# A change to a kernel

A Trainium2 kernel in Tile. Each change is traced through the code before it is run; then its result is given, and at the end why.

## The inputs

The reference program's inputs, by name, type and shape:

~~~text
L0_attn_X: float32 [1, 1024, 256]
L0_attn_ln_w: float32 [256]
L0_attn_ln_b: float32 [256]
L0_attn_W_in: float32 [256, 768]
L0_attn_W_out: float32 [256, 256]
L0_ffn_Wg: float32 [8, 256, 256]
L0_ffn_Wu: float32 [8, 256, 256]
L0_ffn_Wd: float32 [8, 256, 256]
L0_ffn_Ga: float32 [2, 256, 64]
L0_ffn_Gb: float32 [2, 64, 256]
L0_ffn_Ua: float32 [2, 256, 64]
L0_ffn_Ub: float32 [2, 64, 256]
L0_ffn_Da: float32 [2, 256, 64]
L0_ffn_Db: float32 [2, 64, 256]
L0_ffn_Wr: float32 [256, 8]
L0_ffn_temperature: float32 [1]
L1_attn_Wq: float32 [256, 2048]
L1_attn_Wk: float32 [256, 2048]
L1_attn_Wv: float32 [256, 2048]
L1_attn_Wb: float32 [256, 16]
L1_attn_bb: float32 [16]
L1_attn_Wg: float32 [256, 2048]
L1_attn_Wo: float32 [2048, 256]
L1_attn_qconv_w: float32 [2048, 4]
L1_attn_qconv_b: float32 [2048]
L1_attn_kconv_w: float32 [2048, 4]
L1_attn_kconv_b: float32 [2048]
L1_attn_qn_w: float32 [128]
L1_attn_qn_b: float32 [128]
L1_attn_kn_w: float32 [128]
L1_attn_kn_b: float32 [128]
L1_ffn_gate_weight: float32 [16, 256]
L1_ffn_gate_up_weights: float32 [16, 352, 256]
L1_ffn_down_weights: float32 [16, 256, 176]
L1_ffn_shared_gate_up: float32 [704, 256]
L1_ffn_shared_down: float32 [256, 352]
~~~

## The kernel

This version passes the check below. Parts that the changes do not touch are left out, as marked.

~~~python
import math
from contextlib import ExitStack
import concourse.bass as bass
import concourse.tile as tile
from concourse import mybir
from concourse.masks import make_identity
from concourse._compat import with_exitstack
F32, I32, U32 = mybir.dt.float32, mybir.dt.int32, mybir.dt.uint32
AF = mybir.ActivationFunctionType
ALU = mybir.AluOpType
AX = mybir.AxisListType
PSUM = bass.MemoryType.PSUM
P = 128
T = 1024
TT = T // P
HALF = 512
D = 256
KC = D // P
EPS = 1e-5
H = 16
DH = 16
SLOT = 32
ROT = DH // 2
DK = 128
HG = 2
E0, F0, R0, NL = 8, 256, 64, 2
E1, F1, TOP1 = 16, 176, 4
FS = 2 * F1
SP1 = 14
CP, CT = 112, 3
CAP = CP * CT
SLOTS = SP1 * T
SPARE = 16 * T
FD = FS + (E1 - SP1) * F1
FG1 = 4
UNITS = ((0, 2), (2, 2), (4, 4))
L1F = [(lo, min(FG1 * P, FD - lo)) for lo in range(0, FD, FG1 * P)]
FT = F1 - P
UP = 64
GW = 2 * P + UP + FT
SW = KC * GW + 2 * D
S3 = 3
XW, XID, XR = D, D + SP1, D + 16
G_CENTER = 1.0 / math.e
G_LOWER = 0.5 - math.log(4.0 / 3.0)
G_UPPER = 0.5
C_LNW, C_LNB, C_QCW, C_KCW, C_QCB, C_KCB, C_QNW, C_QNB, C_KNW, C_KNB, C_ALL = (
    0, 2, 4, 68, 132, 148, 164, 165, 166, 167, 168,
)
class Net:
    def __init__(self, ctx, tc, a, out):
        self.tc, self.nc, self.a, self.out = tc, tc.nc, a, out
        nc = self.nc
        self.const = ctx.enter_context(tc.tile_pool(name="const", bufs=1))
        self.keep = ctx.enter_context(tc.tile_pool(name="keep", bufs=1))
        self.wpool = ctx.enter_context(tc.tile_pool(name="wts", bufs=2))
        self.small = ctx.enter_context(tc.tile_pool(name="small", bufs=4))
        self.row = ctx.enter_context(tc.tile_pool(name="row", bufs=3))
        self.dram = ctx.enter_context(tc.tile_pool(name="dram", bufs=1, space=bass.MemoryType.DRAM))
        self.x = self.keep.tile([P, TT, D], F32, name="x")
        self.acc = self.keep.tile([P, TT, D], F32, name="acc")
        self.hT = self.keep.tile([P, KC, T], F32, name="hT")
        xin = a["x"].rearrange("(t p) d -> p t d", p=P)
        def load_x(i):
            nc.sync.dma_start(out=self.x[:, 2 * i : 2 * i + 2, :], in_=xin[:, 2 * i : 2 * i + 2, :])
        self.load_x = load_x
        self.cp = self.const.tile([P, C_ALL], F32, name="cp")
# ... lines 68 to 70 left out
        self.ident = self.const.tile([P, P], F32, name="ident")
        make_identity(nc, self.ident)
        self.nhalf = self.const.tile([P, TT], F32, name="nhalf")
        nc.gpsimd.memset(self.nhalf, -0.5)
        self.mv0 = self.const.tile([P, TT, 2], F32, name="mv0")
        self.mvs = self.const.tile([P, 3, TT, 2], F32, name="mvs")
        self.rss = self.const.tile([P, 3, TT], F32, name="rss")
        self.norms = [0] * (TT // 2)
        self.rs0 = self.const.tile([P, TT], F32, name="rs0")
# ... lines 80 to 84 left out
        with tc.tile_pool(name="late", reuse_waits="tile", bufs=1) as late:
            self.w_out = late.tile([P, KC, D], F32, name="w_out")
            self.oT = late.tile([P, H * SLOT // P, T], F32, name="oT")
            with tc.tile_pool(name="awts", reuse_waits="tile", bufs=1) as aw:
                self.w_in = aw.tile([P, KC, 3 * D], F32, name="w_in")
                self.rope = aw.tile([P, TT, 3, ROT], F32, name="rope")
                nc.sync.dma_start(out=self.w_in, in_=a["w_in"].rearrange("(k p) f -> p k f", p=P))
                nc.sync.dma_start(out=self.rope, in_=a["rope"].rearrange("(t p) j c -> p t j c", p=P))
                self.low = aw.tile([NL * R0, 6, D], F32, name="low")
                self.attention0()
            self.experts0()
        with tc.tile_pool(name="route", reuse_waits="tile", bufs=1) as self.route:
# ... lines 97 to 106 left out
        for _ in range(2):
# ... lines 108 to 112 left out
    def load_next(self, after=None):
# ... lines 114 to 117 left out
        w = self.wpool.tile([P, 3 * FG1 * D], F32, tag="w", name=f"w_{kind}_{g}")
        def put(at, n, *shape):
            v = w[:, at : at + n]
            if len(shape) == 2:
                return v.rearrange("p (a b) -> p a b", a=shape[0])
            return v.rearrange("p (a b c) -> p a b c", a=shape[0], b=shape[1])
# ... lines 124 to 162 left out
    def scales(self, srcs):
        nc = self.nc
        n = len(srcs)
        mv = self.small.tile([P, n, 2], F32, tag="mv", name="mv")
        for i, src in enumerate(srcs):
            st = self.small.tile([P, 6], F32, tag="st", name="st")
            nc.vector.bn_stats(st, src)
            nc.vector.bn_aggr(mv[:, i, :], st)
        ve, rs, nb = (self.small.tile([P, n], F32, tag=t, name=t) for t in ("ve", "rs", "nb"))
# ... lines 172 to 175 left out
    def pair(self, v, tp):
        return [v[:, 2 * tp + i, :] for i in range(2)]
    def pinned(self, ins):
        return self.tc.keep_in_program_order(ins)
    def turning(self, ps, tp, acc=None):
        nc, pinned = self.nc, self.pinned
        xs, accs = self.pair(self.x, tp), self.pair(self.acc, tp)
        def small(tag, *shape):
            return self.small.tile([P, 2, *shape], F32, tag=tag, name=tag)
        def stats(mv, i, src):
            st = self.small.tile([P, 6], F32, tag="st", name="st")
            pinned(nc.vector.bn_stats(st, src))
            pinned(nc.vector.bn_aggr(mv[:, i, :], st))
        def scale(mv, rs):
            ve = small("ve")
            pinned(nc.vector.tensor_scalar(ve, mv[:, :, 1], EPS, None, ALU.add))
            nc.gpsimd.tensor_tensor(rs, ve, self.nhalf[:, 0:2], ALU.pow)
        n = self.norms[tp]
# ... lines 194 to 202 left out
        yield
        mv2, rs2 = small("mv", 2), small("rs")
        for i, x in enumerate(xs):
            pinned(nc.vector.scalar_tensor_tensor(x, accs[i], rs[:, i : i + 1], x, ALU.mult, ALU.add))
            yield
            stats(mv2, i, x)
            yield
        scale(mv2, rs2)
        yield
        nb = small("nb")
        pinned(nc.vector.scalar_tensor_tensor(nb, mv2[:, :, 0], -1.0, rs2, ALU.mult, ALU.mult))
        yield
        if n == 2:
            h = self.hrow[:, 2 * tp : 2 * tp + 2, 0:D]
        else:
            h = self.row.tile([P, 2, D], F32, tag="h2", name="h")
        for i, x in enumerate(xs):
            nc.scalar.activation(
                h[:, i, :], x, AF.Identity, scale=rs2[:, i : i + 1], bias=nb[:, i : i + 1]
            )
        ps = (yield) or ps
        self.turn(ps, h, tp)
        yield
    SCALED, NORMED, PIECES = 5, 10, 12
    def turn(self, ps, h, tp):
        nc = self.nc
        pt = ps.tile([P, KC, 2, P], F32, tag="b1", name="pt")
        for i in range(2):
            for k in range(KC):
                nc.tensor.transpose(pt[:, k, i, :], h[:, i, k * P : (k + 1) * P], self.ident)
        nc.scalar.copy(
            self.hT[:, :, 2 * tp * P : (2 * tp + 2) * P], pt.rearrange("p k i t -> p k (i t)")
        )
    def turn_over(self, ps, tts):
        def take(t, n):
            for _ in range(n):
                next(t)
        t = self.turning(ps, tts[0] // 2)
        if tts[0] // 2 % 2 == 0:
            take(t, self.SCALED)
            self.first_pair = t
            return
        first = self.first_pair
        take(first, self.NORMED - self.SCALED)
        take(t, self.SCALED)
        take(first, self.PIECES - self.NORMED)
        take(t, self.PIECES - self.SCALED)
        for t in (first, t):
            self.todo.extend([None, None, lambda ps, t=t: t.send(ps)])
    def shifted(self):
        nc = self.nc
        lost = self.small.tile([P, 3, TT], F32, tag="lost", bufs=1, name="lost")
        shift = self.small.tile([P, TT], F32, tag="shift", bufs=1, name="shift")
        nc.gpsimd.tensor_tensor(lost, self.mvs[:, :, :, 0], self.rss, ALU.mult)
        nc.gpsimd.tensor_tensor(shift, lost[:, 0, :], lost[:, 1, :], ALU.add)
        nc.gpsimd.tensor_tensor(shift, shift, lost[:, 2, :], ALU.add)
        nc.gpsimd.tensor_scalar(shift, shift, -1.0, None, ALU.mult)
        for tt in range(TT):
            x = self.x[:, tt, :]
            self.pinned(nc.scalar.activation(x, x, AF.Identity, bias=shift[:, tt : tt + 1]))
    def catch_up(self, ps, n):
        while self.todo and n > 0:
            step = self.todo.pop(0)
            if step is not None:
                step(ps)
            n -= 1
    def turn_out(self, ps, tts):
        nc = self.nc
        rs, nb = self.scales([self.acc[:, tt, :] for tt in tts])
        outv = self.out.rearrange("(t p) d -> p t d", p=P)
        for i, tt in enumerate(tts):
            x, acc = self.x[:, tt, :], self.acc[:, tt, :]
            nc.scalar.activation(
                acc, acc, AF.Identity, scale=rs[:, i : i + 1], bias=nb[:, i : i + 1]
            )
            nc.vector.tensor_tensor(x, x, acc, ALU.add)
            nc.sync.dma_start(out=outv[:, tt, :], in_=x)
    def merged(self, ps):
        nc = self.nc
        views = self.loaded[0]
        for e in range(NL):
            r = slice(e * R0, (e + 1) * R0)
            for i in range(3):
                pl = ps.tile([P, KC, D], F32, tag="b1", name="pl")
# ... lines 287 to 294 left out
    def normed0(self, tts):
# ... lines 296 to 298 left out
        for i, tt in enumerate(tts):
            st = self.small.tile([P, 6], F32, tag="st", name="st")
            nc.vector.bn_stats(st, self.x[:, tt, :])
            nc.vector.bn_aggr(mv[:, i, :], st)
        ve, rsx = (self.small.tile([P, n], F32, tag=t, name=t) for t in ("ve0", "rsx0"))
# ... lines 304 to 306 left out
        for i, tt in enumerate(tts):
            xn = self.row0.tile([P, D], F32, tag="h", bufs=6, name="xn")
# ... lines 309 to 313 left out
    def normed_by_channel(self, tt, xn, ps):
        nc = self.nc
        pt = ps.tile([P, KC, P], F32, tag="b1", name="pt")
        for k in range(KC):
            nc.tensor.transpose(pt[:, k, :], xn[:, k * P : (k + 1) * P], self.ident)
        for k in range(KC):
            nc.scalar.activation(
                self.hT[:, k, tt * P : (tt + 1) * P], pt[:, k, :], AF.Identity,
                scale=self.cp[:, C_LNW + k : C_LNW + k + 1],
                bias=self.cp[:, C_LNB + k : C_LNB + k + 1],
            )
    def project0(self, tt, ps, qk, va, rotate):
        nc = self.nc
        pq = ps.tile([P, 2 * D], F32, tag="b1", name="pq")
        pv = ps.tile([P, D], F32, tag="b1", name="pv")
# ... lines 329 to 336 left out
        ra = self.row0.tile([P, 2 * H, ROT], F32, tag="ra", bufs=2, name="ra")
        rb = self.row0.tile([P, 2 * H, ROT], F32, tag="rb", bufs=2, name="rb")
# ... lines 339 to 343 left out
        if rotate is not nc.vector:
            turn = self.row0.tile([P, 2 * H, ROT], F32, tag="rc", bufs=2, name="rc")
# ... lines 346 to 352 left out
    def attention0(self):
        nc, tc = self.nc, self.tc
        G = P // SLOT
        NG = H // G
        QT = TT // 2
        with ExitStack() as ctx:
            self.row0 = ctx.enter_context(tc.tile_pool(name="a_row", reuse_waits="tile", bufs=2))
            big = ctx.enter_context(tc.tile_pool(name="a_big", reuse_waits="tile", bufs=1))
            qkp = ctx.enter_context(tc.tile_pool(name="a_qk", reuse_waits="tile", bufs=2))
            pp = ctx.enter_context(tc.tile_pool(name="a_p", reuse_waits="tile", bufs=6))
            ps = ctx.enter_context(tc.tile_pool(name="a_ps", reuse_waits="tile", bufs=7, space=PSUM))
            pso = ctx.enter_context(tc.tile_pool(name="a_pso", reuse_waits="tile", bufs=1, space=PSUM))
            qk = big.tile([P, TT, 2, H, SLOT], F32, name="qk")
            va = big.tile([P, TT, H, SLOT], F32, name="va")
            oT = self.oT
            kT = big.tile([P, NG, T], F32, name="kT")
# ... lines 369 to 373 left out
            def turned(dst, g, j, hf):
                pt = ps.tile([P, QT, P], F32, tag="b1", name="pt")
                for i in range(QT):
                    s = qk[:, hf * QT + i, j, g * G : (g + 1) * G, :].rearrange("p h c -> p (h c)")
                    nc.tensor.transpose(pt[:, i, :], s, self.ident)
                nc.scalar.copy(dst, pt.rearrange("p a b -> p (a b)"))
            def rows(j):
                return slice(j * SLOT, (j + 1) * SLOT)
            def half(hf):
                return slice(hf * HALF, (hf + 1) * HALF)
# ... lines 384 to 386 left out
            def unsigned(n):
                qh, g = steps[n]
                raws[n] = qkp.tile([P, HALF], F32, tag="qT", bufs=2, name=f"qT_{qh}_{g}")
                turned(raws[n], g, 0, qh)
            def signed(n):
                qh, g = steps[n]
                ready[qh, g] = qkp.tile([P, HALF], F32, tag="qTm", name=f"qTm_{qh}_{g}")
                turned(ready[qh, g], g, 0, qh)
            def largest(first):
# ... lines 396 to 398 left out
                for n, (qh, g) in enumerate(steps):
                    raw = raws.pop(n)
                    pm = self.small.tile([P, QT, G, 2], F32, tag="pm", bufs=2, name="pm")
                    for s, (kh, tt, pair) in enumerate(order):
                        if n == 0 and s == len(order) // 2:
                            turned(kT[:, 0, half(1)], 0, 1, 1)
                        scs = [ps.tile([P, HALF], F32, tag="b1", name="sc") for _ in range(2)]
# ... lines 406 to 435 left out
            def gather(n):
                while sums and n > 0:
                    if len(sums) > 1 and n > 1 and sums[0][0] is sums[1][0]:
                        sums.pop(0)
                        sums.pop(0)[0](slice(0, HALF))
                        n -= 2
                        continue
                    do, c = sums.pop(0)
                    if c is not None:
                        do(c)
                    n -= 1
            def attend(qh, g, alone):
                qm = ready.pop((qh, g))
                po = []
                def summed(st, pe):
                    def do(c):
                        if st == 0:
                            po.append(pso.tile([P, HALF], F32, tag="po", name="po"))
                        for j in range(G):
                            nc.tensor.matmul(
                                po[0][rows(j), c], va[:, st, g * G + j, :], pe[j // 2][:, j % 2, c],
                                start=(st == 0), stop=(st == TT - 1 and c.stop == HALF),
                            )
                        if st == TT - 1 and c.stop == HALF:
                            nc.scalar.copy(oT[:, g, half(qh)], po[0])
# ... lines 461 to 464 left out
                def score(sc, st, j):
                    nc.tensor.matmul(
                        sc, kT[rows(j), g, st * P : (st + 1) * P], qm[rows(j), :],
                        start=True, stop=True,
                    )
                scale = 1.0 / math.sqrt(DH)
                for st in range(TT):
                    pe = {}
                    pairs = list(reversed(range(G // 2)))
                    if alone():
                        scs = []
                        for pair in pairs:
                            pe[pair] = pp.tile([P, 2, HALF], F32, tag="pe", name="pe")
                            for i in range(2):
                                scs.append((pair, i, ps.tile([P, HALF], F32, tag="b1", name="sc")))
# ... lines 480 to 487 left out
                    for pair in pairs:
                        pe[pair] = pp.tile([P, 2, HALF], F32, tag="pe", name="pe")
                        for i in range(2):
                            sc = ps.tile([P, HALF], F32, tag="b1", name="sc")
# ... lines 492 to 500 left out
            def finished_slowly():
                for _ in range(6):
                    yield
                for tp in range(QT // 2):
                    cx = self.row.tile([P, 2, H, DH], F32, tag="h2", name="cx")
# ... lines 506 to 513 left out
                    def acc(i):
                        po = ps.tile([P, D], F32, tag="b1", name="po")
                        projected(2 * tp + i, cT[:, :, i, :], po)
# ... lines 517 to 519 left out
            def by_token(tt, dst, ps):
                pt = ps.tile([P, H, SLOT], F32, tag="b1", name="pt")
                for g in range(NG):
                    nc.tensor.transpose(
                        pt[:, g * G : (g + 1) * G, :].rearrange("p h c -> p (h c)"),
                        oT[:, g, tt * P : (tt + 1) * P], self.ident,
                    )
                rec = self.small.tile([P, H, 1], F32, tag="rec", name="rec")
                self.pinned(nc.vector.reciprocal(rec, pt[:, :, DH : DH + 1]))
                self.pinned(
                    nc.vector.tensor_tensor(dst, pt[:, :, 0:DH], rec.to_broadcast([P, H, DH]), ALU.mult)
                )
            def by_channel(cx, ps):
                cx = cx.rearrange("p i h c -> p i (h c)")
                pc = ps.tile([P, KC, 2, P], F32, tag="b1", name="pc")
                for i in range(2):
                    for k in range(KC):
                        nc.tensor.transpose(pc[:, k, i, :], cx[:, i, k * P : (k + 1) * P], self.ident)
                cT = self.row.tile([P, KC, 2, P], F32, tag="cT", bufs=2, name="cT")
                nc.scalar.copy(cT, pc)
                return cT
            def projected(tt, cT, po):
                for k in range(KC):
                    nc.tensor.matmul(
                        po, cT[:, k, :], self.w_out[:, k, :], start=(k == 0), stop=(k == KC - 1)
                    )
                self.pinned(
                    nc.vector.scalar_tensor_tensor(
                        self.acc[:, tt, :], self.x[:, tt, :], self.rs0[:, tt : tt + 1], po,
                        ALU.mult, ALU.add,
                    )
                )
            def finished(qh):
                tps = range(qh * QT // 2, (qh + 1) * QT // 2)
                cxs = {}
                def one(tp, i, ps):
                    if i == 0:
                        cxs[tp] = self.row.tile([P, 2, H, DH], F32, tag="h2", name="cx")
                    by_token(2 * tp + i, cxs[tp][:, i, :, :], ps)
                def two(tp, ps):
                    cxs[tp] = by_channel(cxs[tp], ps)
                def three(tp, ps):
                    cT = cxs.pop(tp)
                    po = ps.tile([P, 2, D], F32, tag="b1", name="po")
                    for i in range(2):
                        projected(2 * tp + i, cT[:, :, i, :], po[:, i, :])
                    self.turn_over(ps, [2 * tp, 2 * tp + 1])
# ... lines 567 to 579 left out
            def project(tt):
                if tt + 1 < TT:
                    self.normed_by_channel(*xns[tt + 1], ps)
                self.project0(tt, ps, qk, va, nc.vector if tt < 6 else nc.gpsimd)
# ... lines 584 to 586 left out
            def beside():
# ... lines 588 to 596 left out
                ve = self.small.tile([P, TT], F32, tag="ve1", bufs=1, name="ve1")
# ... lines 598 to 602 left out
            def pull():
                nonlocal pulled
                pulled += 1
                return next(ahead)
# ... lines 607 to 627 left out
            for _ in after:
                pass
            self.todo.extend(finished(1))
    def first_k(self, pool, sc, n, k):
        nc = self.nc
        sh = [P, TT, n]
        top = pool.tile([P, TT, 8], F32, name="top8")
        for tt in range(TT):
            nc.vector.max(top[:, tt, :], sc[:, tt, :])
        least = top[:, :, k - 1 : k].to_broadcast(sh)
        within = pool.tile(sh, F32, name="within")
        nc.gpsimd.memset(within, 1.0)
        nc.gpsimd.memset(within[:, :, 0:1], 0.0)
        gt, eq, nth = (pool.tile(sh, F32, name=s) for s in ("gt", "eq", "nth"))
        more = pool.tile([P, TT, 1], F32, name="more")
# ... lines 643 to 653 left out
    def by_token(self, pool, ps, w, n):
        nc = self.nc
        wT = pool.tile([n, T], F32, name="wT")
        for hf in range(2):
            pt = ps.tile([n, 4, P], F32, tag="b1", name="pt")
            for i in range(4):
                nc.tensor.transpose(pt[:, i, :], w[:, hf * 4 + i, :], self.ident)
            nc.scalar.copy(wT[:, hf * HALF : (hf + 1) * HALF], pt.rearrange("n a b -> n (a b)"))
        return wT
    def logits(self, ps, wr, n):
        nc = self.nc
        pl = ps.tile([P, TT, n], F32, tag="b1", name="pl")
        for tt in range(TT):
            for k in range(KC):
                nc.tensor.matmul(
                    pl[:, tt, :], self.hT[:, k, tt * P : (tt + 1) * P], wr[:, k, :],
                    start=(k == 0), stop=(k == KC - 1),
                )
        return pl
    def in_dram(self, name, w, n):
        d = self.dram.tile([n, T], F32, name=name)
        self.nc.sync.dma_start(out=d, in_=w)
        return d
    def gated(self, ps, tmp, wg, wu, mid, m, hf, part=None):
# ... lines 678 to 682 left out
        pg = ps.tile([m, n], F32, tag="b1", name="pg")
        pu = ps.tile([m, n], F32, tag="b1", name="pu")
# ... lines 685 to 687 left out
        sg = tmp.tile([m, n], F32, tag="sg", name="sg")
        nc.scalar.activation(sg, pg, AF.Silu)
        nc.vector.tensor_tensor(mid, sg, pu, ALU.mult)
    def down(self, ps, pieces, first, hf=None, then=None, more=None):
        nc = self.nc
        begin, end = (0, TT) if hf is None else (hf * TT // 2, (hf + 1) * TT // 2)
        units = [list(range(tt, tt + 2)) for tt in range(begin, end, 2)]
        for tts in units:
            po = ps.tile([P, len(tts), D], F32, tag="b1", name="po")
            for i, tt in enumerate(tts):
                at = tt - begin
                for n, (left, right) in enumerate(pieces):
                    nc.tensor.matmul(
                        po[:, i, :], left[:, at * P : (at + 1) * P], right,
                        start=(n == 0), stop=(n == len(pieces) - 1),
                    )
            dst = self.acc[:, tts[0] : tts[-1] + 1, :]
            if more is not None:
                nc.vector.tensor_tensor(dst, more[:, tts[0] : tts[-1] + 1, :], po, ALU.add)
            elif first:
                nc.scalar.copy(dst, po)
            else:
                nc.vector.tensor_tensor(dst, dst, po, ALU.add)
            if then is not None:
                then(ps, tts)
    def experts(self, ps, tmp, midp, groups, route, weigh, then):
        nc = self.nc
        def start(g, tiles, hf):
            mid = midp.tile([P, len(tiles), HALF], F32, tag="mid", name=f"mid_{g}_{hf}")
            return g, tiles, hf, mid
        def gates(half, some=slice(None)):
            g, tiles, hf, mid = half
            for i, (wg, wu, right, m, row) in list(enumerate(tiles))[some]:
                self.gated(ps, tmp, wg, wu, mid[0:m, i, :], m, hf)
                self.catch_up(ps, 2)
                if g > 1:
                    weight(half, i)
        def weight(half, i):
            g, tiles, hf, mid = half
            m, row = tiles[i][3:]
            w = weigh(row, m)
            if w is not None:
                v = mid[0:m, i, :]
                nc.vector.tensor_tensor(v, v, w[0:m, hf * HALF : (hf + 1) * HALF], ALU.mult)
        def down(*parts):
            pieces = [
                (mid[0:m, i, :], right)
                for _, tiles, _, mid in parts
                for i, (wg, wu, right, m, row) in enumerate(tiles)
            ]
            g, _, hf, _ = parts[-1]
            last = g == len(groups) - 1
            self.down(ps, pieces, g == 0, hf, then if last else None)
            if hf == 1:
                self.load_next()
        a, b = groups[0](), groups[1]()
        halves = {}
        for hf in range(2):
            for g, tiles in ((0, a), (1, b)):
                halves[g, hf] = start(g, tiles, hf)
                if (g, hf) == (1, 1):
                    gates(halves[g, hf], slice(0, -2))
                    next(route)
                    gates(halves[g, hf], slice(-2, None))
                else:
                    gates(halves[g, hf])
            self.catch_up(ps, len(self.todo))
            if hf == 0:
                next(route)
        for g in range(2):
            for hf in range(2):
# ... lines 759 to 779 left out
    def experts0(self):
        nc, tc, a = self.nc, self.tc, self.a
        with ExitStack() as ctx:
            one = ctx.enter_context(tc.tile_pool(name="b_one", reuse_waits="tile", bufs=1))
            midp = ctx.enter_context(tc.tile_pool(name="b_mid", reuse_waits="tile", bufs=4))
            tmp = ctx.enter_context(tc.tile_pool(name="b_tmp", reuse_waits="tile", bufs=3))
            wp = ctx.enter_context(tc.tile_pool(name="b_w", reuse_waits="tile", bufs=4))
            ps = ctx.enter_context(tc.tile_pool(name="b_ps", reuse_waits="tile", bufs=8, space=PSUM))
            wr = one.tile([P, KC, E0], F32, name="wr")
            nc.sync.dma_start(out=wr, in_=a["e0_wr"].rearrange("(k p) e -> p k e", p=P))
            temp = one.tile([P, 1], F32, name="temp")
            nc.sync.dma_start(out=temp, in_=a["e0_t"].partition_broadcast(P))
            spreads = {}
            def route():
                w = self.router0(one, ps, wr, temp)
                yield
                spreads["all"] = self.in_dram("w0", self.by_token(one, ps, w, E0), E0)
                yield
            def weigh(row, m):
                if row not in spreads:
                    t = wp.tile([P, T], F32, tag="w", name="w")
                    nc.sync.dma_start(out=t, in_=spreads["all"][row, :].partition_broadcast(P))
                    spreads[row] = t
                return spreads[row]
            def group(g):
                wg, wu, wd = self.loaded.pop(0)
                return [
                    (
                        lambda k, e=e, f=f: wg[:, e * KC + k, f * P : (f + 1) * P],
                        lambda k, e=e, f=f: wu[:, e * KC + k, f * P : (f + 1) * P],
                        wd[:, e * KC + f, :], P, 2 * g + e,
                    )
                    for e in range(2) for f in range(F0 // P)
                ]
            groups = [lambda g=g: group(g) for g in range(E0 // 2)]
            self.experts(ps, tmp, midp, groups, route(), weigh, self.turn_over)
    def router0(self, one, ps, wr, temp):
        nc = self.nc
        sh = [P, TT, E0]
        def new(name, shape=sh):
            return one.tile(shape, F32, name=name)
# ... lines 821 to 835 left out
        def normed(v, s):
            nc.vector.tensor_scalar(s, s, 1e-8, None, ALU.max)
            nc.vector.reciprocal(s, s)
            nc.vector.tensor_tensor(v, v, s.to_broadcast(sh), ALU.mult)
        def total(v, name):
            s = new(name, [P, TT, 1])
            nc.vector.tensor_reduce(s, v, AX.X, ALU.add)
            return s
# ... lines 844 to 848 left out
        some = new("some", [P, TT, 1])
# ... lines 850 to 855 left out
    def attention1(self):
        nc, tc, a = self.nc, self.tc, self.a
        C = P
        NC = T // C
        with ExitStack() as ctx:
            one = ctx.enter_context(tc.tile_pool(name="c_one", reuse_waits="tile", bufs=1))
            sp = ctx.enter_context(tc.tile_pool(name="c_st", reuse_waits="tile", bufs=9))
            ps = ctx.enter_context(tc.tile_pool(name="c_ps", reuse_waits="tile", bufs=4, space=PSUM))
            ps2 = ctx.enter_context(tc.tile_pool(name="c_ps2", reuse_waits="tile", bufs=2, space=PSUM))
            idr = one.tile([P, NC, C], F32, name="idr")
            nc.vector.tensor_copy(idr, self.ident.unsqueeze(1).to_broadcast([P, NC, C]))
            wb = one.tile([P, KC, H], F32, name="wb")
            nc.sync.dma_start(out=wb, in_=a["wb"].rearrange("(k p) h -> p k h", p=P))
            bb = one.tile([H, 1], F32, name="bb")
            nc.sync.dma_start(out=bb, in_=a["bb"].unsqueeze(1))
            btok = one.tile([P, NC, H], F32, name="btok")
            rows = self.dram.tile([2, H, T], F32, name="rows")
            two = ctx.enter_context(tc.tile_pool(name="c_two", reuse_waits="tile", bufs=2))
            beta, decay, begin, prod = (
                two.tile([H, NC, C], F32, tag=t, name=s)
                for t, s in (("y", "beta"), ("qg", "decay"), ("sn", "begin"), ("gate", "prod"))
            )
            def flat(v):
                return v.rearrange("h c t -> h (c t)")
            def shares(hf):
                c = slice(hf * HALF, (hf + 1) * HALF)
                pb = ps.tile([H, HALF], F32, tag="b1", name="pb")
                for k in range(KC):
                    nc.tensor.matmul(
                        pb, wb[:, k, :], self.hT[:, k, c], start=(k == 0), stop=(k == KC - 1)
                    )
                nc.scalar.activation(flat(beta)[:, c], pb, AF.Sigmoid, bias=bb)
            nc.gpsimd.memset(begin, 0.0)
            def decays(hf):
                n = slice(hf * NC // 2, (hf + 1) * NC // 2)
                pt = ps.tile([P, NC // 2, H], F32, tag="b1", name="pt")
# ... lines 892 to 904 left out
            def column(at):
                return self.cp[:, at : at + 1]
            def convolved(h, hh, w, cw, cb, nw, nb, z):
                px = ps2.tile([P, T], F32, tag="x2", name="px")
                y = two.tile([P, T], F32, tag="y", name="y")
                def taps(lo, hi):
                    nc.scalar.activation(
                        y[:, lo:hi], px[:, lo:hi], AF.Identity,
                        scale=column(cw + 4 * h + 3), bias=column(cb + h),
                    )
                    for j in range(1, 4):
                        at = max(lo, j)
                        nc.vector.scalar_tensor_tensor(
                            y[:, at:hi], px[:, at - j : hi - j], column(cw + 4 * h + 3 - j),
                            y[:, at:hi], ALU.mult, ALU.add,
                        )
# ... lines 921 to 936 left out
                st = self.small.tile([P, NC, 6], F32, tag="st8", name="st8")
                for hf in range(2):
                    pt = ps.tile([P, 4, P], F32, tag="b1", name="pt")
# ... lines 940 to 945 left out
                def new(name):
                    return self.small.tile([P, NC], F32, tag=name, name=name)
                d, mean, ve, rs, shift = (new(s) for s in ("d8", "mean8", "ve8", "rs8", "shift8"))
                nc.vector.tensor_tensor(d, st[:, :, 1], st[:, :, 4], ALU.subtract)
                nc.vector.scalar_tensor_tensor(mean, d, -0.5, st[:, :, 1], ALU.mult, ALU.add)
# ... lines 951 to 955 left out
                nc.gpsimd.tensor_tensor(rs, ve, self.nhalf, ALU.pow)
                nc.vector.scalar_tensor_tensor(shift, mean, -1.0, rs, ALU.mult, ALU.mult)
                yield
                sn = two.tile([P, NC, P], F32, tag="sn", name="sn")
                for n in range(NC):
                    nc.scalar.activation(
                        sn[:, n, :], pts[n // 4][:, n % 4, :], AF.Identity,
                        scale=rs[:, n : n + 1], bias=shift[:, n : n + 1],
                    )
                yield
                for hf in range(2):
                    pt = ps.tile([P, 4, P], F32, tag="b1", name="pt")
                    for i in range(4):
                        nc.tensor.transpose(pt[:, i, :], sn[:, hf * 4 + i, :], self.ident)
                    nc.scalar.activation(
                        z[:, hf * HALF : (hf + 1) * HALF], pt.rearrange("p a b -> p (a b)"),
                        AF.Identity, scale=column(nw), bias=column(nb),
                    )
                yield
            groups = {}
            def begin_group(g):
                wq, wk, wv, wg, wo = self.loaded.pop(0)
                og = two.tile([P, HG, T], F32, tag="og", name="og")
                vb = two.tile([P, NC, HG, DK], F32, tag="vb", name="vb")
                groups[g] = (wq, wk, wv, wg, wo, og, vb)
            def values(g):
                wv, vb = groups[g][2], groups[g][6]
                for n in range(0, NC, 2):
                    pv = ps.tile([P, 2, HG, DK], F32, tag="b1", name="pv")
# ... lines 985 to 998 left out
            def enter(h):
# ... lines 1000 to 1003 left out
                kn = two.tile([P, T], F32, tag="kn", name="kn")
                qn = two.tile([P, T], F32, tag="qn", name="qn")
                dec = two.tile([P, NC, C], F32, tag="dec", name="dec")
                spread = two.tile([P, 2, T], F32, tag="spread", name="spread")
                gate = two.tile([P, T], F32, tag="gate", name="gate")
# ... lines 1009 to 1012 left out
                def gated(hf):
                    c = slice(hf * HALF, (hf + 1) * HALF)
                    pg = ps.tile([P, HALF], F32, tag="b1", name="pg")
                    for k in range(KC):
                        nc.tensor.matmul(
                            pg, wg[:, k, hh * DK : (hh + 1) * DK], self.hT[:, k, c],
                            start=(k == 0), stop=(k == KC - 1),
                        )
                    nc.scalar.activation(gate[:, c], pg, AF.Silu)
# ... lines 1022 to 1064 left out
            def tok(n):
                return slice(n * C, (n + 1) * C)
            def attend(h):
# ... lines 1068 to 1070 left out
                qg = two.tile([P, T], F32, tag="qg", name="qg")
# ... lines 1072 to 1074 left out
                def chunks(hf):
                    return enumerate(range(hf * 4, hf * 4 + 4))
                def by_token(hf):
                    pk = ps.tile([P, 4, DK], F32, tag="b1", name="pk")
                    for i, n in chunks(hf):
                        nc.tensor.transpose(pk[:, i, :], kn[:, tok(n)], self.ident)
                    ke = kes[hf] = two.tile([P, 4, DK], F32, tag="ke", name="ke")
                    nc.vector.tensor_tensor(
                        ke, pk, dec[:, hf * 4 : hf * 4 + 4, C - 1 : C].to_broadcast([P, 4, DK]), ALU.mult
                    )
                def within(hf):
                    nonlocal state
                    psc = ps.tile([P, 4, C], F32, tag="b1", name="psc")
                    for i, n in chunks(hf):
                        nc.tensor.matmul(psc[:, i, :], kn[:, tok(n)], qn[:, tok(n)], start=True, stop=True)
                    pr = prs[hf] = two.tile([P, 4, C], F32, tag="pr", name="pr")
                    nc.vector.tensor_tensor(pr, psc, dec[:, hf * 4 : hf * 4 + 4, :], ALU.mult)
                    pkv = ps.tile([P, 4, DK], F32, tag="b1", name="pkv")
# ... lines 1093 to 1098 left out
                    for i, n in chunks(hf):
                        if n == NC - 1:
                            continue
                        new = sp.tile([P, DK], F32, tag="state", name="state")
# ... lines 1103 to 1110 left out
                def gathered(hf):
                    po = ps.tile([P, 4, C], F32, tag="b1", name="po")
# ... lines 1113 to 1125 left out
                if h == H - 1:
# ... lines 1127 to 1136 left out
                    sums = [ps2.tile([P, 2, HALF], F32, tag="x2", name="sums") for _ in range(2)]
# ... lines 1138 to 1164 left out
            for _ in enter(0):
                pass
            for h in range(H):
                ahead = enter(h + 1) if h + 1 < H else iter(())
                for _ in attend(h):
                    next(ahead, None)
                for _ in ahead:
                    pass
                if h >= 1:
                    self.empty(h - 1)
    def ways(self):
        nc = self.nc
        def new(name, *shape, dtype=F32):
            return self.route.tile([P, *shape], dtype, name=name)
# ... lines 1179 to 1182 left out
        self.slots = self.dram.tile([SLOTS, XR], F32, name="slots")
        self.sums = [self.dram.tile([T, D], F32, name=f"sums_{i}") for i in range(2)]
# ... lines 1185 to 1200 left out
        for tt in range(TT):
# ... lines 1202 to 1205 left out
    def slot_rows(self, e):
        return self.slots[e * T : e * T + CAP, :].rearrange("(i p) c -> p i c", p=CP)
    def empty(self, n):
        nc = self.nc
        if n < SP1:
            self.pinned(nc.sync.dma_start(out=self.slot_rows(n), in_=self.blank[0:CP, :, :]))
        if n < TT:
            for d in self.sums:
                self.pinned(nc.sync.dma_start(out=d[n * P : (n + 1) * P, :], in_=self.blank[:, 0, 0:D]))
    def experts1(self):
        nc, tc, a = self.nc, self.tc, self.a
        with ExitStack() as ctx:
            def pool(name, bufs, **more):
                return ctx.enter_context(tc.tile_pool(name=name, reuse_waits="tile", bufs=bufs, **more))
            one, midp, tmp, wp = pool("d_one", 1), pool("d_mid", 1), pool("d_tmp", 3), pool("d_w", 1)
            sw, xsp, tp_, sp, small = (
                pool("d_sw", 2), pool("d_xs", 3), pool("d_xt", 2), pool("d_s", 3), pool("d_small", 2)
            )
            mk = pool("d_mk", 4)
            ps = pool("d_ps", 8, space=PSUM)
            wr = one.tile([P, KC, E1], F32, name="wr")
            nc.sync.dma_start(out=wr, in_=a["e1_wrT"].rearrange("(k p) e -> p k e", p=P))
            rems = [one.tile([P, CAP], F32, name=f"rem_{i}") for i in range(3)]
# ... lines 1229 to 1231 left out
            def load(t):
                lo, n = t * S3, min(S3, SP1 - t * S3)
                w = sw.tile([P, S3, SW], F32, tag="sw", name=f"sw_{t}")
                nc.sync.dma_start(
                    out=w[:, 0:n, :], in_=a["e1_s"][lo : lo + n].rearrange("e p c -> p e c")
                )
                triples[t] = w
            def weights(e):
                w = triples[e // S3][:, e % S3, :]
                return (
                    w[:, 0 : KC * GW].rearrange("p (k f) -> p k f", k=KC),
                    w[:, KC * GW :].rearrange("p (f d) -> p f d", f=2),
                )
            def behind(ins, others):
                for name in others:
                    info = mybir.DependencyInfo(mybir.DependencyClass.Sync, mybir.DependencyReason.DATA)
                    tc.add_manual_dep(ins.ins, name, info, reason="the same rows")
            w = one.tile([P, TT, E1], F32, name="w")
            chosen = one.tile([P, TT, E1], F32, name="chosen")
            within = one.tile([P, TT, E1], F32, name="within")
            nc.gpsimd.memset(within, 1.0)
            nc.gpsimd.memset(within[:, :, 0:1], 0.0)
            place = one.tile([P, TT, TOP1], I32, name="place")
            counts = one.tile([P, len(UNITS), E1], F32, name="counts")
            def routed(u):
# ... lines 1257 to 1259 left out
                def new(name, *shape):
                    return small.tile([P, TT // 2, *shape], F32, tag=name, name=name)[:, 0:N]
                v, c = w[:, n, :], chosen[:, n, :]
                pl = ps.tile(sh, F32, tag="b1", name="pl")
# ... lines 1264 to 1300 left out
                pr = ps.tile(sh, F32, tag="b1", name="pr")
# ... lines 1302 to 1336 left out
            def crowded():
                pc = ps.tile([P, E1], F32, tag="b1", name="pc")
                for u in range(len(UNITS)):
                    nc.tensor.matmul(
                        pc, self.ones, counts[:, u, :], start=(u == 0), stop=(u == len(UNITS) - 1)
                    )
                most = one.tile([P, 1], F32, name="most")
                nc.vector.tensor_reduce(most, pc[:, 0:SP1], AX.X, ALU.max)
                over = one.tile([P, 1], I32, name="over")
                nc.vector.tensor_scalar(over, most, 100.0, None, ALU.is_gt)
                return nc.values_load(
                    over[0:1, 0:1], min_val=0, max_val=1,
                    skip_runtime_bounds_check_because="the result of a comparison",
                )
            spread = {}
            def spreads():
                n = E1 - SP1
                wT = one.tile([n, T], F32, name="wT")
                for hf in range(2):
                    pt = ps.tile([n, 4, P], F32, tag="b1", name="pt")
# ... lines 1357 to 1360 left out
                for lo in range(FS // P * P, FD, P):
                    m = min(P, FD - lo)
                    t = wp.tile([P, T], F32, name=f"w_{lo}")
# ... lines 1364 to 1371 left out
            def group(g):
                gT, uT, dT = self.loaded.pop(0)
                begin, rows = L1F[g]
                for i in range(-(-rows // P)):
                    lo = begin + i * P
                    m = min(P, begin + rows - lo)
                    tiles.append((
                        lambda k, i=i, m=m: gT[:, k, i * P : i * P + m],
                        lambda k, i=i, m=m: uT[:, k, i * P : i * P + m],
                        dT[0:m, i, :], m, lo,
                    ))
            group(0)
            mids = [
                midp.tile([P, -(-FD // P), HALF], F32, name=f"mid_{hf}") for hf in range(2)
            ]
            def gates(i, hf, part=None):
                wg, wu, right, m, lo = tiles[i]
                self.gated(ps, tmp, wg, wu, mids[hf][0:m, i, :], m, hf, part)
# ... lines 1390 to 1403 left out
                gates(i, 0, late)
            self.catch_up(ps, len(self.todo))
            group(1)
            gates(FG1, 0)
            next(units[2])
            for i in range(FG1 + 1, len(tiles)):
                gates(i, 0)
            gates(0, 1)
            next(units[2])
            gates(1, 1)
            spreads()
            gates(2, 1)
            full = crowded()
            for i in range(3, len(tiles)):
                gates(i, 1)
            self.shifted()
            def weighted(hf):
                for i, (wg, wu, right, m, lo) in enumerate(tiles):
                    if lo in spread:
                        v = mids[hf][0:m, i, :]
                        nc.vector.tensor_tensor(
                            v, v, spread[lo][0:m, hf * HALF : (hf + 1) * HALF], ALU.mult
                        )
            def products(hf):
                return [(mids[hf][0:m, i, :], right) for i, (wg, wu, right, m, lo) in enumerate(tiles)]
            def silu_times(g, pg, pu, mid):
                nc.scalar.activation(g, pg, AF.Silu)
                nc.vector.tensor_tensor(mid, g, pu, ALU.mult)
            def gated(e, right, n, mid, rem):
                wg, _ = weights(e)
                outs = []
                for lo, m in ((0, P), (P, P), (2 * P, UP + FT)):
                    p = ps.tile([m, n], F32, tag="b1", name="pe")
# ... lines 1437 to 1441 left out
                g = sp.tile([P, 2, CAP], F32, tag="g", name="g")
# ... lines 1443 to 1445 left out
            def to_slots():
                rows, marks, turned, inner, added = {}, {}, {}, {}, {}
                def fetch(e):
                    rows[e] = xsp.tile([CP, CT, XR], F32, tag="xs", name="xs")
                    nc.sync.dma_start(out=rows[e], in_=self.slot_rows(e))
                def turn(e):
                    xT = turned[e] = tp_.tile([P, KC, CAP], F32, tag="xT", name="xT")
                    for k in range(KC):
                        pt = ps.tile([P, CAP], F32, tag="b1", name="pt")
# ... lines 1455 to 1463 left out
                    share = mk.tile([CP, CT, 1], F32, tag="share", name="share")
                    number = mk.tile([CP, CT, 1], I32, tag="number", name="number")
# ... lines 1466 to 1469 left out
                def middle(e):
                    mid = sp.tile([P, CAP], F32, tag="mid", name="mid")
                    inner[e] = mid, rems[e % 3]
                    xT = turned.pop(e)
                    gated(e, lambda k: xT[:, k, :], CAP, mid, rems[e % 3])
                def out(e):
                    share, number = marks.pop(e)
                    wd = weights(e)[1]
                    ys = sp.tile([CP, CT, D], F32, tag="ys", name="ys")
                    for lo in range(0, CT, 2):
                        n = min(2, CT - lo)
                        po = ps.tile([CP, n, D], F32, tag="b1", name="po")
                        for i in range(n):
                            c = slice((lo + i) * CP, (lo + i + 1) * CP)
                            for f in range(2):
                                nc.tensor.matmul(
                                    po[:, i, :], inner[e][f][:, c], wd[:, f, :],
                                    start=(f == 0), stop=(f == 1),
                                )
                        for i in range(n):
                            nc.scalar.activation(
                                ys[:, lo + i, :], po[:, i, :], AF.Copy,
                                scale=share[:, lo + i, :],
                            )
                    for i in range(CT):
                        sent = nc.gpsimd.indirect_dma_start(
                            out=self.sums[e % 2][:, :],
                            out_offset=bass.IndirectOffsetOnAxis(
                                ap=number[:, i, :].bitcast(U32), axis=0
                            ),
                            in_=ys[:, i, :], in_offset=None, bounds_check=T - 1,
                            oob_is_err=False, compute_op=ALU.add,
                        )
                        tc.declare_no_dep(
                            sent.ins, group=f"added_{e}", reason="an expert has a token once"
                        )
                        tc.add_to_no_dep_group(f"added_{e}", sent.ins)
                        behind(sent, added.get(e - 2, ()))
                        added.setdefault(e, []).append(sent.ins.name)
                fetch(0)
                load(0)
                fetch(1)
                fetch(2)
                load(1)
                turn(0)
                for e in range(SP1):
                    if e + 1 < SP1:
                        turn(e + 1)
                    if e + 3 < SP1:
                        fetch(e + 3)
                    middle(e)
                    if e > 0:
                        out(e - 1)
                    if e in (3, 4):
                        weighted(e - 3)
                    if e > 0 and e % S3 == 0 and (e // S3 + 1) * S3 < SP1:
                        load(e // S3 + 1)
                out(SP1 - 1)
                last = (SP1 - 1) % 2
                halves = [slice(hf * TT // 2, (hf + 1) * TT // 2) for hf in range(2)]
                pairs = [slice(tp * 2, tp * 2 + 2) for tp in range(TT // 2)]
                got = self.hT.rearrange("p k t -> p (k t)").rearrange("p (t d) -> p t d", d=D)
                other = self.hrow[:, :, 0:D]
                def fetched(dst, which, tts, e):
                    rows = slice(tts.start * P, tts.stop * P)
                    read = nc.sync.dma_start(
                        out=dst[:, tts, :],
                        in_=self.sums[which][rows, :].rearrange("(t p) d -> p t d", p=P),
                    )
                    behind(read, added[e])
                for tts in halves:
                    fetched(other, 1 - last, tts, SP1 - 2)
                for tts in pairs:
                    fetched(got, last, tts, SP1 - 1)
                def plus(dst, x, y):
                    nc.vector.tensor_tensor(dst, x, y, ALU.add)
                acc = self.acc
                self.down(ps, products(0), True, 0, None, other)
                for tts in pairs[:2]:
                    plus(acc[:, tts, :], acc[:, tts, :], got[:, tts, :])
                    self.turn_out(ps, [tts.start, tts.start + 1])
                for tts in pairs[2:]:
                    plus(other[:, tts, :], other[:, tts, :], got[:, tts, :])
                self.down(ps, products(1), True, 1, lambda ps, tts: self.turn_out(ps, tts), other)
            def to_all():
                for hf in range(2):
                    weighted(hf)
                    self.down(ps, products(hf), True, hf)
                for e in range(SP1):
                    if e % S3 == 0:
                        load(e // S3)
                    wd = weights(e)[1]
                    for q in range(TT // 2):
                        n = 2 * P
                        mid = sp.tile([P, CAP], F32, tag="mid", name="mid")
                        rem = rems[(TT // 2 * e + q) % 3]
                        gated(e, lambda k: self.hT[:, k, q * n : (q + 1) * n], n, mid[:, 0:n], rem)
                        for i in range(2):
                            tt = 2 * q + i
                            po = ps.tile([P, D], F32, tag="b1", name="po")
                            for f, left in enumerate((mid, rem)):
                                nc.tensor.matmul(
                                    po, left[:, i * P : (i + 1) * P], wd[:, f, :],
                                    start=(f == 0), stop=(f == 1),
                                )
                            acc = self.acc[:, tt, :]
                            nc.vector.scalar_tensor_tensor(
                                acc, po, self.hrow[:, tt, XW + e : XW + e + 1], acc, ALU.mult, ALU.add
                            )
                for tp in range(TT // 2):
                    self.turn_out(ps, [2 * tp, 2 * tp + 1])
# ... lines 1581 to 1585 left out
def sandwich_kernel(ctx: ExitStack, tc: tile.TileContext, a, out):
    Net(ctx, tc, a, out)
def _rope_table():
    import numpy as np
    f = np.float32
    inv = (f(1.0) / np.power(f(10000.0), np.arange(0, ROT, 2, dtype=f) / f(ROT))).astype(f)
    ang = (np.arange(T, dtype=f)[:, None] * inv[None, :]).astype(f)
    t = np.zeros((T, 3, ROT), f)
    t[:, 0, :] = np.repeat(np.cos(ang), 2, axis=-1)
    t[:, 1, : ROT // 2] = np.sin(ang)
    t[:, 2, : ROT // 2] = -np.sin(ang)
    return t
# ... lines 1598 to 1600 left out
    def swap(v):
        return v.transpose(0, 2, 1)
    def by_channel(v):
        return v.reshape(H, DK, -1).transpose(1, 0, 2).reshape(DK, -1)
# ... lines 1605 to 1617 left out
    slots = np.zeros((SP1, P, SW), f)
# ... lines 1619 to 1643 left out
def kernel(**inputs):
# ... lines 1645 to 1648 left out
    aps = {
        k: nc.dram_tensor(f"in_{k}", v.shape, mybir.dt.from_np(v.dtype), kind="ExternalInput").ap()
        for k, v in arrays.items()
    }
    out = nc.dram_tensor("out_y", (T, D), F32, kind="ExternalOutput").ap()
# ... lines 1654 to 1658 left out
~~~

## The check

Each version is built for the chip and then run in the instruction-level simulator with its race detector on. The run must end, and the outputs must be finite and agree with the reference within bounds. A version can fail by a data race, a semaphore race, a deadlock, NaN or inf, wrong values, a read of memory that it has not written, or a refusal by the build. The simulator fills memory that was never written with NaN and refuses most reads of bytes that still belong to an earlier tile. Tile gives a tile its slot at its first write; tiles of one tag take their slots in the order in which the code first writes them, while other ready work may be reordered; a deadlock over slots is found when the kernel is built.

## Change 1, to the kernel above

~~~diff
--- before.py
+++ after.py
@@ -251,15 +251,16 @@
             self.todo.extend([None, None, lambda ps, t=t: t.send(ps)])
     def shifted(self):
         nc = self.nc
-        lost = self.small.tile([P, 3, TT], F32, tag="lost", bufs=1, name="lost")
-        shift = self.small.tile([P, TT], F32, tag="shift", bufs=1, name="shift")
+        lost = self.route.tile([P, 3, TT], F32, name="lost")
+        shift = self.route.tile([P, TT], F32, name="shift")
         nc.gpsimd.tensor_tensor(lost, self.mvs[:, :, :, 0], self.rss, ALU.mult)
         nc.gpsimd.tensor_tensor(shift, lost[:, 0, :], lost[:, 1, :], ALU.add)
         nc.gpsimd.tensor_tensor(shift, shift, lost[:, 2, :], ALU.add)
         nc.gpsimd.tensor_scalar(shift, shift, -1.0, None, ALU.mult)
-        for tt in range(TT):
+        def add(tt):
             x = self.x[:, tt, :]
-            self.pinned(nc.scalar.activation(x, x, AF.Identity, bias=shift[:, tt : tt + 1]))
+            nc.scalar.activation(x, x, AF.Identity, bias=shift[:, tt : tt + 1])
+        return add
     def catch_up(self, ps, n):
         while self.todo and n > 0:
             step = self.todo.pop(0)
@@ -1416,7 +1417,7 @@
             full = crowded()
             for i in range(3, len(tiles)):
                 gates(i, 1)
-            self.shifted()
+            shift = self.shifted()
             def weighted(hf):
                 for i, (wg, wu, right, m, lo) in enumerate(tiles):
                     if lo in spread:
@@ -1522,6 +1523,8 @@
                         out(e - 1)
                     if e in (3, 4):
                         weighted(e - 3)
+                    if 0 <= e - 3 < TT:
+                        shift(e - 3)
                     if e > 0 and e % S3 == 0 and (e // S3 + 1) * S3 < SP1:
                         load(e // S3 + 1)
                 out(SP1 - 1)
@@ -1552,6 +1555,8 @@
                     plus(other[:, tts, :], other[:, tts, :], got[:, tts, :])
                 self.down(ps, products(1), True, 1, lambda ps, tts: self.turn_out(ps, tts), other)
             def to_all():
+                for tt in range(TT):
+                    shift(tt)
                 for hf in range(2):
                     weighted(hf)
                     self.down(ps, products(hf), True, hf)
~~~

### Trace

1. The diff, hunk by hunk.
- Hunk 1, `shifted`: `lost` [128, 3, 8] and `shift` [128, 8] move from `self.small` (own tags, `bufs=1`) to `self.route`. The loop of eight pinned activations on `self.x[:, tt, :]` becomes a closure `add(tt)`, without `pinned`, and is returned.
- Hunk 2, `experts1`: the local name `shift` holds the closure.
- Hunk 3, `to_slots`: trip `e` calls `shift(e - 3)` when `0 <= e - 3 < TT`.
- Hunk 4, `to_all`: eight calls `shift(tt)` at the top.
- No PSUM tile, DMA or hand-written semaphore is touched.

2. Is the `route` pool open? `with tc.tile_pool(name="route", reuse_waits="tile", bufs=1) as self.route:` opens after `experts0`. `experts1` names `self.hrow`, `self.slot_rows` and `self.sums`; `ways` takes its tiles from `self.route.tile` and creates `self.slots` and `self.sums`. The call of `experts1` itself lies in left-out lines of `__init__`, as do the lines 1581 to 1585 that use `full`, `to_slots` and `to_all`. The printed lines show `ways` using `self.route`; they do not print where the block ends.

3. Pool order and space. The two tiles are made in `route` while the `d_*` pools of `experts1` are open. Tiles are symbolic when made, and addresses come at scheduling, so `route` grows for its whole life. `lost` is 3 × 8 × 4 = 96 bytes a partition and `shift` is 8 × 4 = 32 bytes. The same 128 bytes leave `small`, which was opened in `__init__` before all of these and lives throughout. The peak during `attention1` and `experts1` is unchanged, and the earlier phases gain 128 bytes.

4. Do the tags collide? With no `tag`, the tag follows the name, so `lost` and `shift` each get one slot of a `bufs=1` pool. A second `route` tile under either name would wait on that slot. The printed `route` users are `ways` (its `new(name, ...)` calls are left out) and now `shifted`. The other `shift` in sight, in `convolved`, is `new("shift8")` in `self.small`. `shifted` is called once, so each tag has one printed tile.

5. Who writes the bytes before the first read? The four GpSimd lines are unchanged: `lost` from `self.mvs[:, :, :, 0]` and `self.rss`, then `shift` whole from `lost[:, 0, :] + lost[:, 1, :]`, plus `lost[:, 2, :]`, times -1.0. All 8 columns are written at `shift = self.shifted()`, ahead of both paths. Each of these instructions reads what the one before wrote on the same partitions, and Tile tracks those read-after-write edges.

6. Does the name `shift` resolve? Inside `add`, `shift` is the tile local to `shifted`. Inside `to_slots` and `to_all`, `shift` is the closure in `experts1`; neither function assigns the name in its printed lines. `share`, `number`, `spread` are the neighbours, and none shadows it.

7. The loop in `to_slots`, SP1 = 14, TT = 8:
- e = 0, 1, 2: e - 3 = -3, -2, -1, no call.
- e = 3: `weighted(0)`, `shift(0)`, then `load(2)` since (1 + 1) × 3 = 6 < 14.
- e = 4: `weighted(1)`, `shift(1)`.
- e = 7: `shift(4)`, bias column `shift[:, 4:5]`.
- e = 10: `shift(7)`, column 7:8, the last of 8.
- e = 11, 12, 13: 8, 9, 10 fail `< TT`.
Every tt from 0 to 7 is shifted exactly once, in bounds.

8. Is `x` read between the old place and the new? The old loop ran before either path. In the `to_slots` loop, `fetch` reads `slots`, `turn` reads `rows`, `middle` and `out` use weights, `mid`, `rems`, `ys`, and `weighted` uses `mids`. No printed line touches `self.x`. Its next use is `turn_out`: `nc.vector.tensor_tensor(x, x, acc, ALU.add)` and the store, first called in `for tts in pairs[:2]` after `out(SP1 - 1)`. All eight shifts precede it in the code, and the dependency on `self.x[:, tt, :]` orders ScalarE's write before VectorE's read.

9. Can the shift apply twice? `to_slots` and `to_all` each end in `turn_out` for all tokens and each stores the whole output, and `full` is a run-time value from `nc.values_load`. They are two alternatives: running both would add `acc` into `x` twice already. One path runs, so each tile gets one add. In `to_all`, tt = 0..7 come first and `turn_out` comes last, in `for tp in range(TT // 2)`.

10. Does the `shift` tile live long enough? It is written outside the conditional and read in both arms. A tile's release depends on all its accessors. Were the release placed wrongly across arms, harm needs a later tile in the same bytes; the tag has a single tile (step 4) and `route` outlasts the `d_*` pools. `w`, `rems`, `mids` and `self.hrow` are likewise written outside and used in both arms, which shows the form builds; the safety rests on the single slot with no successor.

11. What goes with `pinned`? It was `tc.keep_in_program_order`, a placement on the queue. Without it the scheduler may move an activation among ready ScalarE work. Its inputs, `x[:, tt, :]` last written in `turning` and `shift` from GpSimd, are complete under edges from outside the block. The last reader of unshifted `x` in `turning`, the activation that writes `h`, is earlier in the code, so a write-after-read edge holds it ahead.

12. Neighbours on ScalarE. In the loop they include `Silu` in `gated` and `Copy` in `out`. The Trainium skill, ScalarE: Activation LUTs, says cheap functions such as identity and copy are in every table set, and warns that a missing function gives wrong values unless the back end places a load, which it normally does. `Identity` with a [128, 1] fp32 SBUF bias is the operand form of the removed line, on SBUF only. The activation takes no slot and waits on nothing inside the arm, so it cannot join a cycle over `b1`, `xs` or `sw` slots.

13. Weighing. No step found a fault that the printed lines make certain. What remains possible sits in unseen lines: a name clash or an early close of `route`, which would show as a refusal or deadlock at build. The riskiest new access is the read of `shift[:, tt : tt + 1]` inside the two arms, long after its write. It is closed by `shift = self.route.tile([P, TT], F32, name="shift")`, a slot that no other tile takes, and the coverage is closed by `if 0 <= e - 3 < TT` with SP1 = 14. The version should build, run to the end and match the reference.

Verdict before the run: it passes the check (chance of passing: 87 in 100).

### Result

The version passed the check.

## Why change 1 passed

A near version deadlocked:

~~~text
DeadlockException: Deadlock detected!
Tile shift_9251 (needed by I-9253, InstTensorTensor from kernel.py::257) is waiting for a slot of tag 'shift' (without tag= or offset=, a tile's tag is its name) of pool 'small' (bufs=1); all of that tag's slots are held by shift_8334.
If the tiles on a line above must be live at the same time, raise bufs= for their tag or give some of them another tag.
  line 1661, in kernel: with tile.TileContext(nc) as tc:
~~~

From that version to this one:

~~~diff
--- before.py
+++ after.py
@@ -252,15 +252,14 @@
     def shifted(self):
         nc = self.nc
-        lost = self.small.tile([P, 3, TT], F32, tag="lost", bufs=1, name="lost")
-        shift = self.small.tile([P, TT], F32, tag="shift", bufs=1, name="shift")
+        lost = self.route.tile([P, 3, TT], F32, name="lost")
+        shift = self.route.tile([P, TT], F32, name="shift")
         nc.gpsimd.tensor_tensor(lost, self.mvs[:, :, :, 0], self.rss, ALU.mult)
         nc.gpsimd.tensor_tensor(shift, lost[:, 0, :], lost[:, 1, :], ALU.add)
         nc.gpsimd.tensor_tensor(shift, shift, lost[:, 2, :], ALU.add)
         nc.gpsimd.tensor_scalar(shift, shift, -1.0, None, ALU.mult)
-        for tt in range(TT):
+        def add(tt):
             x = self.x[:, tt, :]
-            yield
-            self.pinned(nc.scalar.activation(x, x, AF.Identity, bias=shift[:, tt : tt + 1]))
-        yield
+            nc.scalar.activation(x, x, AF.Identity, bias=shift[:, tt : tt + 1])
+        return add
     def catch_up(self, ps, n):
         while self.todo and n > 0:
@@ -1419,6 +1418,5 @@
             for i in range(3, len(tiles)):
                 gates(i, 1)
-            shifting = self.shifted()
-            next(shifting)
+            shift = self.shifted()
             def weighted(hf):
                 for i, (wg, wu, right, m, lo) in enumerate(tiles):
@@ -1526,6 +1524,6 @@
                     if e in (3, 4):
                         weighted(e - 3)
-                    if e >= 3:
-                        next(shifting, None)
+                    if 0 <= e - 3 < TT:
+                        shift(e - 3)
                     if e > 0 and e % S3 == 0 and (e // S3 + 1) * S3 < SP1:
                         load(e // S3 + 1)
@@ -1558,6 +1556,6 @@
                 self.down(ps, products(1), True, 1, lambda ps, tts: self.turn_out(ps, tts), other)
             def to_all():
-                for _ in self.shifted():
-                    pass
+                for tt in range(TT):
+                    shift(tt)
                 for hf in range(2):
                     weighted(hf)
~~~

The change could most easily have broken in the life of the `shift` tile. It is written before the two paths and read inside both. The deciding rule comes from the message: a tile holds a slot of its tag, and a second tile of that tag in a `bufs=1` slot waits until the first is released.

The near version built two such tiles. `shifting = self.shifted()` with `next(shifting)` wrote the first, likely `shift_8334`, ahead of the paths, for readers in `to_slots`. Then `for _ in self.shifted():` in `to_all` asked for another under `tag="shift", bufs=1`. That is `shift_9251`, whose first write, the GpSimd `tensor_tensor` I-9253, found the only slot held. Why the first tile was not yet released is not printed; likely its release falls after the whole conditional.

The passing version calls `shift = self.shifted()` once, and `return add` gives both paths a closure over the same tile. `to_all` runs `shift(tt)` and allocates no second `shift` tile, so no tile waits for that slot. The original kernel had the same `tag="shift", bufs=1` lines and was protected by its single call. Whether the move to `self.route` was needed as well is not run. The simulator pass settles nothing about the chip.

The trace in hindsight. The forecast was right. Steps 4 and 10 decided it: "`shifted` is called once", so the tag has a single tile and no successor. The near version's deadlock is what a second call produces. Step 13 credits the `self.route.tile` line; the slot stays uncontested because of the single call and `return add`. Step 10 went too far in listing `w` among the tiles used in both arms: no printed line of `to_slots` or `to_all` uses the tile `w` of `experts1`, and the argument does not need it. Steps 2, 4, 9 and 10 rested on left-out lines: the extent of `route`, the names in `ways`, and the two paths being alternatives. Step 11 guessed the meaning of `keep_in_program_order` from its name. The pass settles the two open doubts: no name clash blocked the build, and `route` was still open in `experts1`.

To carry over. When a helper that allocates a `bufs=1` tile has its work moved into two alternative paths, count the calls of the helper. A tile made before the paths and another of the same tag made inside one of them can deadlock at build, while one tile shared through a closure does not ask for a second slot.
